# Graph neighbour max-pooling, linear layer, ReLU, residual and row normalisation

A Trainium2 kernel in raw Bass, and a series of changes to it. Each change is traced through the code, then its result is given.

The kernel walks groups of 1024 graph rows as a software pipeline of eight tiles of 128 rows, with a Python prologue, a `Fori` loop and an epilogue built by `run`. The scalar engine marks edges in `code`, the vector engine lists up to 25 neighbours per row, and the tensor engine ranks and sorts the rows by degree. Pool gathers neighbour rows into `nbr` and `over`, the vector engine takes their maximum, and the tensor engine brings the result back to row order and applies the linear layer. Stages lag one another by `AHEAD`, `RLAG` and `FLAG` steps. Explicit semaphores, counted by group and tile, order producers and consumers, and `s_const` counts Pool's progress through the constants that it writes at the start.

## The inputs

The reference program's inputs, by name, type and shape:

~~~text
x: float32 [8, 2048, 256]
adj: int32 [8, 2048, 2048]
L0_gnn_W: float32 [512, 256]
L0_gnn_b: float32 [256]
~~~

## The kernel

This version passes the check below.

~~~python
from contextlib import ExitStack
import concourse.bass as bass
from concourse import mybir
F32 = mybir.dt.float32
F16 = mybir.dt.float16
BF16 = mybir.dt.bfloat16
I32 = mybir.dt.int32
U32 = mybir.dt.uint32
U16 = mybir.dt.uint16
U8 = mybir.dt.uint8
ALU = mybir.AluOpType
ACT = mybir.ActivationFunctionType
AX = mybir.AxisListType
P = 128
S = 25
TOP = 32
NZ = 4
ROUNDS = 3
FAST = 8 * ROUNDS
CH = 256
TG = 8
G = TG * P
HB = TG // 2
AHEAD = 4
RLAG = TG + AHEAD
FLAG = RLAG + TG
ORDER = [4, 0, 7, 1, 6, 2, 5, 3]
BIG = ORDER.index(0)
NGB = 4
NMB = 2
MAIN = 12
OVF = S - MAIN
BASE = 4
DCAP = S + 1
NC = DCAP + 1
SKIP = float(1 << 20)
LOWEST = -3.4028235e38
EPS = 1e-5
COUNTS = list(range(4, MAIN + 1))
def build(nc, x, adj, W, b, out):
    NB, N, C = x.shape
    OUT = W.shape[1]
    NG = NB * N // G
    NCH = N // CH
    KC = C // P
    assert N == 2048 and N % G == 0 and C == OUT == 256 and G % 512 == 0 and NG > 4
    adj_v = adj.rearrange("b n m -> (b n) m").rearrange("(g p t) m -> g t p m", p=P, t=TG)
    x_rows = x.rearrange("b n c -> (b n) c")
    x_v = x_rows.rearrange("(g p h t) c -> g h p t c", p=P, h=2, t=HB)
    out_v = out.rearrange("b n c -> (b n) c").rearrange("(g p h t) c -> g h p t c", p=P, h=2, t=HB)
    W_v = W.rearrange("(k p) n -> p k n", p=P)
    with ExitStack() as ctx:
        def sb(name, shape, dt):
            return ctx.enter_context(nc.sbuf_tensor(name, shape, dt))
        def psum(name, shape, dt):
            return ctx.enter_context(nc.psum_tensor(name, shape, dt))
        def sem(name):
            return ctx.enter_context(nc.semaphore(name))
        score_of = sb("score_of", [P, N], F16)
        chunk_base = sb("chunk_base", [P, NCH, 8], F16)
        column_of = sb("column_of", [P, G], F16)
        place_of = sb("place_of", [P, TG], F32)
        class_deg = sb("class_deg", [P, NC], F16)
        table_end = sb("table_end", [P, NG], F32)
        ones = sb("ones", [P, P], F16)
        ident = sb("ident", [P, P], F16)
        before = sb("before", [P, P], F16)
        onesf = sb("onesf", [P, P], F32)
        identf = sb("identf", [P, P], F32)
        zeros = sb("zeros", [P, 1], F32)
        eps = sb("eps", [P, 1], F32)
        w_sb = sb("w_sb", [P, 2 * KC, OUT], F32)
        b_sb = sb("b_sb", [1, OUT], F32)
        adj_sb = sb("adj_sb", [P, NMB, N], I32)
        code = sb("code", [P, TG, N], U16)
        code_bytes = code[:].bitcast(U8).rearrange("p t (n two) -> p t n two", two=2)
        first = sb("first", [P, 2, NCH, 8], F16)
        chunk_of = sb("chunk_of", [P, 2, NCH, 8], F16)
        cand = sb("cand", [P, TG, NCH, 8], F16)
        rest = sb("rest", [P, 2, NCH * 8], F16)
        top = sb("top", [P, TG, TOP], F16)
        total = sb("total", [P, TG], F32)
        count = sb("count", [P, TG], F32)
        whole = sb("whole", [P, N], F16)
        crowded = sb("crowded", [P, TG + 1], F16)
        crowded_i = sb("crowded_i", [1, TG + 1], I32)
        found = sb("found", [P, TG, FAST], F16)
        deg = sb("deg", [P, TG], F16)
        inclass = sb("inclass", [P, TG, NC], F16)
        above = sb("above", [P, TG, NC], F16)
        above_sum = sb("above_sum", [P, NC], F16)
        picked = sb("picked", [P, TG, NC], F32)
        pos = sb("pos", [P, TG], F32)
        to_sorted = sb("to_sorted", [P, TG, G], F16)
        missing = sb("missing", [P, TG, S], F32)
        minus = sb("minus", [P, TG, S], F32)
        lists = sb("lists", [P, TG, S + 1], I32)
        floor = sb("floor", [P, TG], F32)
        posdiag = sb("posdiag", [P, TG, P], F16)
        posrow = sb("posrow", [P, G], F16)
        from_sorted = sb("from_sorted", [P, 2, G], F32)
        nbr = [sb(f"nbr{i}", [P, MAIN, C], F32) for i in range(NGB)]
        over = [sb(f"over{i}", [P, OVF, C], F32) for i in range(2)]
        agg = sb("agg", [P, 2, C], F32)
        agg_over = sb("agg_over", [P, C], F32)
        aggT = sb("aggT", [P, KC, G], F32)
        x_sb = [sb(f"x_sb{h}", [P, HB, C], F32) for h in range(2)]
        xT = sb("xT", [P, KC, P], F32)
        stats = sb("stats", [P, 6], F32)
        meanvar = sb("meanvar", [P, NZ, 2], F32)
        sd = sb("sd", [P, NZ, 1], F32)
        rstd = sb("rstd", [P, NZ, 1], F32)
        shift = sb("shift", [P, NZ, 1], F32)
        y_sb = [sb(f"y_sb{h}", [P, HB, OUT], F32) for h in range(2)]
        ps_agg = psum("ps_agg", [P, KC, G], F32)
        ps_y = psum("ps_y", [P, 512], F32)
        ps_xT = psum("ps_xT", [P, 512], F32)
        ps_rank = psum("ps_rank", [P, 512], F32)
        ps_pos = psum("ps_pos", [P, 512], F32)
        xT_ps = ps_xT[:, 0:C].rearrange("p (k m) -> p k m", k=KC)
        crowd_ps = ps_pos[0:1, 0:TG + 1]
        place_ps = ps_rank[:, 0:TG * NC].rearrange("p (t c) -> p t c", t=TG)
        list_ps = ps_rank[:, 0:TG * (S + 1)].rearrange("p (t s) -> p t s", t=TG)
        s_const = sem("s_const")
        s_ident = sem("s_ident")
        s_w = sem("s_w")
        s_adj = [sem(f"s_adj{i}") for i in range(NMB)]
        s_x = [sem(f"s_x{h}") for h in range(2)]
        s_store = [sem(f"s_store{h}") for h in range(2)]
        s_blank = sem("s_blank")
        s_mask = sem("s_mask")
        s_zero = sem("s_zero")
        s_aggT = sem("s_aggT")
        s_xT = sem("s_xT")
        s_sd = sem("s_sd")
        s_posrow = sem("s_posrow")
        s_over_zero = sem("s_over_zero")
        s_first = sem("s_first")
        s_chunk = sem("s_chunk")
        s_cand = sem("s_cand")
        s_top = sem("s_top")
        s_rest = sem("s_rest")
        s_crowd = sem("s_crowd")
        s_crowd_i = sem("s_crowd_i")
        s_redo = sem("s_redo")
        s_deg = sem("s_deg")
        s_top_deg = sem("s_top_deg")
        s_class = sem("s_class")
        s_pos = sem("s_pos")
        s_perm = sem("s_perm")
        s_list = sem("s_list")
        s_diag = sem("s_diag")
        s_back = sem("s_back")
        s_max = sem("s_max")
        s_over = sem("s_over")
        s_agg = sem("s_agg")
        s_z = sem("s_z")
        s_stats = sem("s_stats")
        s_mv = sem("s_mv")
        s_rstd = sem("s_rstd")
        s_y = sem("s_y")
        s_crowd_mm = sem("s_crowd_mm")
        s_rank_mm = sem("s_rank_mm")
        s_list_mm = sem("s_list_mm")
        s_pos_mm = sem("s_pos_mm")
        s_back_mm = sem("s_back_mm")
        s_xT_mm = sem("s_xT_mm")
        s_y_mm = sem("s_y_mm")
        s_gather = [sem(f"s_gather{i}") for i in range(NGB)]
        s_over_in = [sem(f"s_over_in{i}") for i in range(2)]
        NH = G // 512
        REDO = 2 * (TOP // 8)
        PARTS = {0: (0, TG - AHEAD + 1), AHEAD - 1: (TG - AHEAD + 1, TG)}
        FIRST = [a for a, _ in PARTS.values()]
        BODIES = (TG - 1 + FLAG + 4) // TG
        def others(t):
            return t - (t > BIG)
        def wait(eng, s, value):
            if not isinstance(value, int) or value > 0:
                eng.wait_ge(s, value)
        def hold(eng, s, value):
            if not isinstance(value, int):
                value = eng.to_reg(value)
            eng.wait_ge(s_const, 2)
            wait(eng, s, value)
        def live(g):
            return not isinstance(g, int) or 0 <= g < NG
        def lagged(k, i, lag):
            d, t = divmod(i - lag, TG)
            return k + d, t
        def run(eng, body):
            for k in range(BODIES):
                body(k)
            with eng.Fori(BODIES, NG) as k:
                body(k)
            for k in range(NG, NG + BODIES):
                body(k)
        def due(k, i, step):
            d, at = divmod(step, TG)
            return k - d if i == at and live(k - d) else None
        block = ctx.enter_context(nc.Block())
        @block.sync
        def _(sp):
            sp.dma_start(w_sb[:], W_v).then_inc(s_w, 16)
            sp.dma_start(b_sb[:], b.rearrange("(a n) -> a n", a=1)).then_inc(s_w, 16)
            def load_adj(g):
                for t in range(TG):
                    wait(sp, s_mask, g * TG + t + 1 - NMB)
                    sp.dma_start(adj_sb[:, t % NMB, :], adj_v[g, t]).then_inc(s_adj[t % NMB], 16)
            load_adj(0)
            with sp.Fori(1, NG) as g:
                load_adj(g)
        @block.gpsimd
        def _(pool):
            def blank(t):
                pool.iota(code[:, t, :], [[0, NCH], [-1, CH]], base=CH - 1, channel_multiplier=0,
                          allow_small_or_imprecise_dtypes=True).then_inc(s_blank, 1)
            pool.memset(zeros[:], 0.0)
            pool.memset(eps[:], EPS)
            pool.memset(ones[:], 1.0).then_inc(s_const, 1)
            pool.wait_ge(s_const, 1)
            pool.affine_select(out=ident[:], in_=ones[:], compare_op=ALU.is_equal, fill=0.0, base=0,
                               pattern=[[-1, P]], channel_multiplier=1).then_inc(s_const, 1)
            blank(0)
            blank(1)
            pool.iota(chunk_base[:], [[-CH, NCH], [0, 8]], base=N - CH, channel_multiplier=0,
                      allow_small_or_imprecise_dtypes=True)
            pool.iota(class_deg[:], [[-1, NC]], base=DCAP, channel_multiplier=0,
                      allow_small_or_imprecise_dtypes=True)
            pool.iota(table_end[:], [[N, NB], [0, NG // NB]], base=N, channel_multiplier=0,
                      allow_small_or_imprecise_dtypes=True)
            pool.affine_select(out=before[:], in_=ones[:], compare_op=ALU.is_gt, fill=0.0, base=0,
                               pattern=[[1, P]], channel_multiplier=-1).then_inc(s_const, 1)
            blank(2)
            blank(3)
            pool.iota(column_of[:], [[1, G]], base=0, channel_multiplier=0,
                      allow_small_or_imprecise_dtypes=True)
            for t, o in enumerate(ORDER):
                pool.iota(place_of[:, t:t + 1], [[0, 1]], base=o * P, channel_multiplier=1,
                          allow_small_or_imprecise_dtypes=True)
            for t in range(4, TG):
                blank(t)
            pool.iota(score_of[:], [[-1, N]], base=N, channel_multiplier=0,
                      allow_small_or_imprecise_dtypes=True)
            pool.memset(onesf[:], 1.0)
            pool.memset(over[0][:], 0.0)
            pool.memset(over[1][:], 0.0).then_inc(s_const, 1)
            def gather(dst, t, slot, s):
                pool.indirect_dma_start(
                    out=dst, out_offset=None, in_=x_rows,
                    in_offset=bass.IndirectOffsetOnAxis(ap=lists[:, t, slot:slot + 1], axis=0),
                    bounds_check=NB * N - 1, oob_is_err=False).then_inc(s, 16)
            def main_slots(t, slot, degree):
                if slot == MAIN:
                    return
                with pool.If(degree > slot):
                    gather(nbr[t % NGB][:, slot, :], t, slot, s_gather[t % NGB])
                    main_slots(t, slot + 1, degree)
                with pool.Else():
                    pool.inc_swdge_sem([s_gather[t % NGB]], [16 * (MAIN - slot)])
            def over_slots(t, slot, degree):
                o = over[t != BIG]
                s = s_over_in[t != BIG]
                gather(o[:, slot - MAIN, :], t, slot, s)
                if slot + 1 < S:
                    with pool.If(degree > slot + 1):
                        over_slots(t, slot + 1, degree)
                    with pool.Else():
                        pool.inc_swdge_sem([s], [16 * (S - slot - 1)])
            def gathers(g):
                for t in range(TG):
                    if t in FIRST:
                        hold(pool, s_list, 3 * (len(PARTS) * g + FIRST.index(t) + 1))
                    degree = pool.value_load(lists[0:1, t, S:S + 1], min_val=0, max_val=DCAP)
                    hold(pool, s_zero, g * TG + t + 1)
                    for slot in range(BASE):
                        gather(nbr[t % NGB][:, slot, :], t, slot, s_gather[t % NGB])
                    main_slots(t, BASE, degree)
                    with pool.If(degree > MAIN):
                        if t == BIG:
                            hold(pool, s_over_zero, g)
                        elif t > 0:
                            hold(pool, s_over, 3 * (g * TG + t - (t - 1 == BIG)))
                        else:
                            hold(pool, s_over, 3 * g * TG)
                        over_slots(t, MAIN, degree)
                        if t != BIG:
                            hold(pool, s_over_in[1], 16 * OVF * (g * (TG - 1) + others(t) + 1))
                    with pool.Else():
                        pool.inc_swdge_sem([s_over_in[t != BIG]], [16 * OVF])
            gathers(0)
            with pool.Fori(1, NG) as g:
                gathers(g)
        @block.scalar
        def _(act):
            act.wait_ge(s_const, 1)
            act.activation(sd[:, 0, :], eps[:], ACT.Sqrt).then_inc(s_sd, 1)
            def load_x(g, h, used):
                wait(act, s_z, used)
                act.dma_start(x_sb[h][:], x_v[g, h]).then_inc(s_x[h], 16)
            def store_y(g, h):
                act.wait_ge(s_y, g * TG + HB * (h + 1))
                act.dma_start(out_v[g, h], y_sb[h][:]).then_inc(s_store[h], 16)
            def make_mask(g, t):
                u = g * TG + t
                act.wait_ge(s_adj[t % NMB], 16 * (g * (TG // NMB) + t // NMB + 1))
                if isinstance(g, int) and g == 0:
                    act.wait_ge(s_blank, t + 1)
                wait(act, s_redo, REDO * (g * TG + t + 1 - TG))
                act.activation(code_bytes[:, t, :, 1], adj_sb[:, t % NMB, :].bitcast(U32),
                               ACT.Sign, accum_out=total[:, t:t + 1]).then_inc(s_mask, 1)
            def copy_posrow(g):
                for n in range(NH):
                    act.wait_ge(s_pos_mm, g * NH + n + 1)
                    if n == 0:
                        wait(act, s_back, g * TG)
                    act.activation(posrow[:, n * 512:(n + 1) * 512], ps_pos[:], ACT.Copy).then_inc(s_posrow, 1)
            def copy_aggT(g):
                act.wait_ge(s_back_mm, (g + 1) * TG)
                wait(act, s_y_mm, g * TG)
                for c in range(KC):
                    act.activation(aggT[:, c, :], ps_agg[:, c, :], ACT.Copy).then_inc(s_aggT, 1)
            def copy_xT(g, t):
                u = g * TG + t
                act.wait_ge(s_xT_mm, u + 1)
                wait(act, s_y_mm, u)
                act.activation(xT[:], xT_ps, ACT.Copy).then_inc(s_xT, 1)
            def clear(g, t):
                wait(act, s_max, g * TG + t + 1 - NGB)
                act.activation(nbr[t % NGB][:], zeros[:].unsqueeze(2).to_broadcast([P, MAIN, C]),
                               ACT.Copy).then_inc(s_zero, 1)
            def clear_over(g):
                act.wait_ge(s_over, 3 * (g * TG + BIG + 1))
                act.activation(over[0][:], zeros[:].unsqueeze(2).to_broadcast([P, OVF, C]),
                               ACT.Copy).then_inc(s_over_zero, 1)
            def deviation(g, t):
                act.wait_ge(s_mv, g * TG + t + 1)
                act.activation(sd[:, t % NZ, :], meanvar[:, t % NZ, 1:2], ACT.Sqrt,
                               bias=eps[:]).then_inc(s_sd, 1)
            def normalise(g, t):
                u = g * TG + t
                act.wait_ge(s_rstd, 2 * (u + 1))
                act.activation(y_sb[t // HB][:, t % HB, :], y_sb[t // HB][:, t % HB, :], ACT.Identity,
                               bias=shift[:, t % NZ, :], scale=rstd[:, t % NZ, :]).then_inc(s_y, 1)
            def body(k):
                for i in range(TG):
                    g = due(k, i, FLAG)
                    if g is not None:
                        copy_aggT(g)
                    for stage, lag in ((deviation, FLAG + 2), (copy_xT, FLAG), (normalise, FLAG + 3)):
                        g, t = lagged(k, i, lag)
                        if live(g):
                            stage(g, t)
                    g = due(k, i, RLAG - 1)
                    if g is not None:
                        copy_posrow(g)
                    if live(k) and i < TG - 1:
                        make_mask(k, i + 1 if i else 0)
                    for h in range(2):
                        g = due(k, i, FLAG - 3 + h * HB)
                        if g is not None:
                            load_x(g, h, (g - 1) * TG + (h + 1) * HB)
                        g = due(k, i, FLAG + 3 + (h + 1) * HB)
                        if g is not None:
                            store_y(g, h)
                    g, t = lagged(k, i, RLAG - NGB)
                    if live(g):
                        clear(g, t)
                    if i == 0 and live(k):
                        make_mask(k, 1)
                    g = due(k, i, RLAG + BIG + 1)
                    if g is not None:
                        clear_over(g)
            act.wait_ge(s_sd, 1)
            run(act, body)
            for h in range(2):
                act.wait_ge(s_store[h], 16 * NG)
        @block.tensor
        def _(pe):
            pe.wait_ge(s_const, 4)
            pe.wait_ge(s_ident, 1)
            pe.wait_ge(s_w, 32)
            def crowd(g):
                pe.wait_ge(s_crowd, 4 * (g + 1))
                wait(pe, s_posrow, NH * g)
                pe.matmul(crowd_ps, ones[:, 0:1], crowded[:], start=True, stop=True).then_inc(s_crowd_mm, 1)
            def rank(g):
                pe.wait_ge(s_class, 3 * (g + 1))
                wait(pe, s_list, 3 * len(PARTS) * g)
                for t in range(TG):
                    pe.matmul(place_ps[:, t, :], before[:], inclass[:, t, :], start=True, stop=False)
                    for e in range(t):
                        pe.matmul(place_ps[:, t, :], ones[:], inclass[:, e, :], start=False, stop=False)
                    mm = pe.matmul(place_ps[:, t, :], ones[:], above_sum[:], start=False, stop=True)
                mm.then_inc(s_rank_mm, 1)
            def sort_lists(g):
                pe.wait_ge(s_perm, g + 1)
                pe.wait_ge(s_top_deg, g + 1)
                for o in range(TG):
                    for t in range(TG):
                        mm = pe.matmul(list_ps[:, o, :], to_sorted[:, t, ORDER[o] * P:(ORDER[o] + 1) * P],
                                       top[:, t, 0:S + 1], start=(t == 0), stop=(t == TG - 1))
                mm.then_inc(s_list_mm, 1)
            def pos_rows(g, n):
                pe.wait_ge(s_diag, g + 1)
                wait(pe, s_posrow, g * NH + n)
                pe.matmul(ps_pos[:], ones[:], posdiag[:, 4 * n:4 * n + 4, :],
                          start=True, stop=True).then_inc(s_pos_mm, 1)
            def bring_back(g, t):
                u = g * TG + t
                if t == 0:
                    wait(pe, s_aggT, KC * g)
                pe.wait_ge(s_agg, u + 1)
                pe.wait_ge(s_back, u + 1)
                for c in range(KC):
                    for n in range(NH):
                        mm = pe.matmul(ps_agg[:, c, n * 512:(n + 1) * 512], agg[:, t % 2, c * P:(c + 1) * P],
                                       from_sorted[:, t % 2, n * 512:(n + 1) * 512],
                                       start=(t == 0), stop=(t == TG - 1))
                mm.then_inc(s_back_mm, 1)
            def linear(g, t):
                u = g * TG + t
                wait(pe, s_z, u)
                y = ps_y[:, 0:OUT]
                pe.matmul(y, onesf[0:1, :], b_sb[:], start=True, stop=False)
                if t == 0:
                    pe.wait_ge(s_aggT, KC * (g + 1))
                for c in range(KC):
                    pe.matmul(y, aggT[:, c, t * P:(t + 1) * P], w_sb[:, KC + c, :], start=False, stop=False)
                pe.wait_ge(s_xT, u + 1)
                for c in range(KC):
                    mm = pe.matmul(y, xT[:, c, :], w_sb[:, c, :], start=False, stop=(c == KC - 1))
                mm.then_inc(s_y_mm, 1)
            def transpose_x(g, t):
                pe.wait_ge(s_x[t // HB], 16 * (g + 1))
                wait(pe, s_xT, g * TG + t)
                for c in range(KC):
                    mm = pe.transpose(xT_ps[:, c, :], x_sb[t // HB][:, t % HB, c * P:(c + 1) * P], identf[:])
                mm.then_inc(s_xT_mm, 1)
            def body(k):
                for i in range(TG):
                    if i == 0 and live(k - 1):
                        sort_lists(k - 1)
                    g = due(k, i, RLAG - 1)
                    if g is not None:
                        pe.wait_ge(s_crowd_i, g + 1)
                        for n in range(NH):
                            pos_rows(g, n)
                    for stage, lag in ((transpose_x, FLAG - 1), (linear, FLAG), (bring_back, RLAG)):
                        if i == TG - 1 and stage is linear and live(k):
                            rank(k)
                        g, t = lagged(k, i, lag)
                        if live(g):
                            stage(g, t)
                    if i == TG - 1 and live(k):
                        crowd(k)
            run(pe, body)
        @block.vector
        def _(dve):
            dve.wait_ge(s_const, 2)
            dve.tensor_copy(identf[:], ident[:]).then_inc(s_ident, 1)
            def chunk(g, t, c):
                u = g * TG + t
                if c == 0:
                    hold(dve, s_mask, u + 1)
                ins = dve.max(first[:, t % 2, c, :], code[:, t, c * CH:(c + 1) * CH])
                if c == NCH - 1:
                    ins.then_inc(s_first, 1)
            def candidates(g, t, n):
                u = g * TG + t
                if n == 0:
                    dve.wait_ge(s_first, u + 1)
                    dve.scalar_tensor_tensor(out=chunk_of[:, t % 2], in0=first[:, t % 2], scalar=float(CH),
                                             in1=chunk_base[:], op0=ALU.is_ge, op1=ALU.mult).then_inc(s_chunk, 1)
                else:
                    dve.wait_ge(s_chunk, u + 1)
                    dve.scalar_tensor_tensor(out=cand[:, t], in0=first[:, t % 2], scalar=float(1 - CH),
                                             in1=chunk_of[:, t % 2], op0=ALU.add, op1=ALU.add).then_inc(s_cand, 1)
            def top_step(g, t, n):
                u = g * TG + t
                r = n // 2
                src = rest[:, (r - 1) % 2, :] if r else cand[:, t].rearrange("p c e -> p (c e)")
                best = top[:, t, 8 * r:8 * r + 8]
                if n % 2 == 0:
                    if r == 0:
                        hold(dve, s_cand, u + 1)
                    else:
                        hold(dve, s_rest, (ROUNDS - 1) * u + r)
                    dve.max(best, src).then_inc(s_top, 1)
                else:
                    hold(dve, s_top, ROUNDS * u + r + 1)
                    dve.match_replace(rest[:, r % 2, :], best, src, 0.0).then_inc(s_rest, 1)
            def count_crowded(g, n):
                if n == 0:
                    dve.wait_ge(s_top, ROUNDS * (g + 1) * TG)
                    dve.tensor_scalar(found[:], top[:, :, 0:FAST], 0.0, None, ALU.is_gt).then_inc(s_crowd, 1)
                elif n == 1:
                    dve.wait_ge(s_crowd, 4 * g + 1)
                    dve.tensor_reduce(count[:], found[:], AX.X, ALU.add).then_inc(s_crowd, 1)
                elif n == 2:
                    dve.wait_ge(s_crowd, 4 * g + 2)
                    dve.tensor_tensor(crowded[:, 0:TG], total[:], count[:], ALU.subtract).then_inc(s_crowd, 1)
                else:
                    dve.wait_ge(s_crowd, 4 * g + 3)
                    dve.tensor_reduce(crowded[:, TG:TG + 1], crowded[:, 0:TG], AX.X, ALU.max).then_inc(s_crowd, 1)
            def search_again(g, t):
                n = g * TG * REDO + t * REDO
                dve.scalar_tensor_tensor(out=whole[:], in0=code[:, t, :], scalar=float(CH), in1=score_of[:],
                                         op0=ALU.is_ge, op1=ALU.mult).then_inc(s_redo, 1)
                n = n + 1
                hold(dve, s_redo, n)
                for r in range(TOP // 8):
                    best = top[:, t, 8 * r:8 * r + 8]
                    dve.max(best, whole[:]).then_inc(s_redo, 1)
                    n = n + 1
                    hold(dve, s_redo, n)
                    if r < TOP // 8 - 1:
                        dve.match_replace(whole[:], best, whole[:], 0.0).then_inc(s_redo, 1)
                        n = n + 1
                        hold(dve, s_redo, n)
            def search_crowded(g):
                hold(dve, s_crowd_i, g + 1)
                any_crowded = dve.value_load(crowded_i[0:1, TG:TG + 1], min_val=0, max_val=P * N)
                with dve.If(any_crowded > 0):
                    for t in range(TG):
                        tile_crowded = dve.value_load(crowded_i[0:1, t:t + 1], min_val=0, max_val=P * N)
                        with dve.If(tile_crowded > 0):
                            search_again(g, t)
                        with dve.Else():
                            dve.sem_inc(s_redo, REDO)
                with dve.Else():
                    dve.sem_inc(s_redo, TG * REDO)
            def cap_degrees(g):
                dve.wait_ge(s_mask, (g + 1) * TG)
                dve.tensor_scalar(deg[:], total[:], float(DCAP), None, ALU.min).then_inc(s_deg, 1)
            def classes(g, n):
                if n == 0:
                    dve.wait_ge(s_deg, g + 1)
                    d = deg[:].unsqueeze(2).to_broadcast([P, TG, NC])
                    c = class_deg[:].unsqueeze(1).to_broadcast([P, TG, NC])
                    dve.tensor_tensor(above[:], d, c, ALU.is_gt).then_inc(s_class, 1)
                    dve.tensor_tensor(inclass[:], d, c, ALU.is_equal).then_inc(s_class, 1)
                else:
                    dve.wait_ge(s_class, 3 * g + 2)
                    with nc.allow_low_precision(reason="counts up to TG"):
                        dve.tensor_reduce(above_sum[:], above[:].rearrange("p t c -> p c t"), AX.X,
                                          ALU.add).then_inc(s_class, 1)
            def file_degrees(g):
                dve.wait_ge(s_redo, REDO * (g + 1) * TG)
                dve.tensor_copy(top[:, :, S], deg[:]).then_inc(s_top_deg, 1)
            def places(g, n):
                if n == 0:
                    if isinstance(g, int) and g == 0:
                        dve.wait_ge(s_const, 4)
                    dve.wait_ge(s_rank_mm, g + 1)
                    dve.tensor_tensor(picked[:], inclass[:], place_ps, ALU.mult).then_inc(s_pos, 1)
                else:
                    dve.wait_ge(s_pos, 2 * g + 1)
                    dve.tensor_reduce(pos[:], picked[:], AX.X, ALU.add).then_inc(s_pos, 1)
            def sort_onehots(g):
                dve.wait_ge(s_pos, 2 * g + 2)
                for t in range(TG):
                    ins = dve.tensor_scalar(to_sorted[:, t, :], column_of[:], pos[:, t:t + 1], None, ALU.is_equal)
                ins.then_inc(s_perm, 1)
            def write_lists(g, a, e):
                n = 3 * (len(PARTS) * g + FIRST.index(a))
                dve.wait_ge(s_list_mm, g + 1)
                dve.tensor_scalar(missing[:, a:e, :], list_ps[:, a:e, 0:S], 0.0, SKIP, ALU.is_le, ALU.mult).then_inc(s_list, 1)
                wait(dve, s_agg, (g - 1) * TG + e)
                dve.tensor_scalar(floor[:, a:e], list_ps[:, a:e, S], float(S), LOWEST, ALU.is_gt, ALU.mult)
                dve.tensor_copy(lists[:, a:e, S], list_ps[:, a:e, S])
                dve.wait_ge(s_list, n + 1)
                dve.scalar_tensor_tensor(out=minus[:, a:e, :], in0=list_ps[:, a:e, 0:S], scalar=-1.0,
                                         in1=missing[:, a:e, :], op0=ALU.mult, op1=ALU.add).then_inc(s_list, 1)
                dve.wait_ge(s_list, n + 2)
                dve.tensor_scalar(lists[:, a:e, 0:S], minus[:, a:e, :], table_end[:, bass.ds(g, 1)], None,
                                  ALU.add).then_inc(s_list, 1)
            def diagonals(g):
                wait(dve, s_pos_mm, NH * g)
                dve.tensor_tensor(posdiag[:], ident[:].unsqueeze(1).to_broadcast([P, TG, P]),
                                  pos[:].unsqueeze(2).to_broadcast([P, TG, P]), ALU.mult).then_inc(s_diag, 1)
            def back_onehots(g, t):
                if t == 0:
                    dve.wait_ge(s_posrow, NH * (g + 1))
                wait(dve, s_back_mm, g * TG + t - 1)
                dve.tensor_scalar(from_sorted[:, t % 2, :], posrow[:], place_of[:, t:t + 1], None,
                                  ALU.is_equal).then_inc(s_back, 1)
            def slots_max(out, buf, n):
                return dve.tensor_reduce(out, buf[:, 0:n, :].rearrange("p s c -> p c s"), AX.X, ALU.max)
            def load_degree(g, t):
                return dve.value_load(lists[0:1, t, S:S + 1], min_val=0, max_val=DCAP)
            def main_max(g, t, counts, degree):
                if len(counts) == 1:
                    dve.wait_ge(s_gather[t % NGB], 16 * MAIN * (g * (TG // NGB) + t // NGB + 1))
                    slots_max(agg[:, t % 2, :], nbr[t % NGB], counts[0]).then_inc(s_max, 1)
                    return
                m = len(counts) // 2
                with dve.If(degree > counts[m - 1]):
                    main_max(g, t, counts[m:], degree)
                with dve.Else():
                    main_max(g, t, counts[:m], degree)
            def over_max(g, t, n):
                u = g * TG + t
                o = over[t != BIG]
                a = agg[:, t % 2, :]
                slots_max(agg_over[:], o, n).then_inc(s_over, 1)
                hold(dve, s_over, 3 * u + 1)
                if t == BIG:
                    dve.sem_inc(s_over, 1)
                else:
                    dve.memset(o[:, 0:n, :], 0.0).then_inc(s_over, 1)
                dve.tensor_tensor(a, a, agg_over[:], ALU.max).then_inc(s_over, 1)
                hold(dve, s_over, 3 * u + 3)
            def tile_max(g, t, degree):
                u = g * TG + t
                hold(dve, s_back_mm, u - 1)
                with dve.If(degree > MAIN):
                    main_max(g, t, [MAIN], degree)
                    hold(dve, s_over_in[t != BIG], 16 * OVF * (g + 1 if t == BIG else g * (TG - 1) + others(t) + 1))
                    hold(dve, s_max, u + 1)
                    with dve.If(degree > MAIN + 8):
                        over_max(g, t, OVF)
                    with dve.Else():
                        over_max(g, t, 8)
                with dve.Else():
                    main_max(g, t, COUNTS, degree)
                    dve.sem_inc(s_over, 3)
            def tile_floor(g, t):
                u = g * TG + t
                dve.wait_ge(s_max, u + 1)
                dve.tensor_scalar(agg[:, t % 2, :], agg[:, t % 2, :], floor[:, t:t + 1], None,
                                  ALU.max).then_inc(s_agg, 1)
            def residual(g, t):
                u = g * TG + t
                wait(dve, s_y, u + 1 - NZ)
                if t % HB == 0:
                    wait(dve, s_store[t // HB], 16 * g)
                dve.wait_ge(s_x[t // HB], 16 * (g + 1))
                dve.wait_ge(s_y_mm, u + 1)
                dve.scalar_tensor_tensor(out=y_sb[t // HB][:, t % HB, :], in0=ps_y[:, 0:OUT], scalar=0.0,
                                         in1=x_sb[t // HB][:, t % HB, :], op0=ALU.max, op1=ALU.add).then_inc(s_z, 1)
            def statistics(g, t):
                dve.wait_ge(s_z, g * TG + t + 1)
                dve.bn_stats(stats[:], y_sb[t // HB][:, t % HB, :]).then_inc(s_stats, 1)
            def aggregate(g, t):
                hold(dve, s_stats, g * TG + t + 1)
                dve.bn_aggr(meanvar[:, t % NZ, :], stats[:]).then_inc(s_mv, 1)
            def scale(g, t):
                dve.wait_ge(s_sd, g * TG + t + 2)
                dve.reciprocal(rstd[:, t % NZ, :], sd[:, t % NZ, :]).then_inc(s_rstd, 1)
            def shift_of(g, t):
                dve.wait_ge(s_rstd, 2 * (g * TG + t) + 1)
                dve.scalar_tensor_tensor(out=shift[:, t % NZ, :], in0=meanvar[:, t % NZ, 0:1], scalar=-1.0,
                                         in1=rstd[:, t % NZ, :], op0=ALU.mult, op1=ALU.mult).then_inc(s_rstd, 1)
            def do(stage, step, *more):
                if live(step[0]):
                    return stage(*step, *more)
            def first_step(k):
                x, e = (k, 0), lagged(k, 0, RLAG)
                z, v = lagged(k, 0, FLAG + 1), lagged(k, 0, FLAG + 2)
                ranked = live(k - 1)
                if ranked:
                    dve.wait_ge(s_crowd_mm, k)
                    dve.tensor_copy(crowded_i[:], crowd_ps).then_inc(s_crowd_i, 1)
                do(back_onehots, e)
                if ranked:
                    search_crowded(k - 1)
                    file_degrees(k - 1)
                do(scale, v)
                degree = do(load_degree, e)
                do(residual, z)
                do(shift_of, v)
                do(tile_max, e, degree)
                do(statistics, z)
                do(tile_floor, e)
                do(chunk, x, 0)
                do(aggregate, z)
                do(chunk, x, 1)
                do(chunk, x, 2)
                if ranked:
                    write_lists(k - 1, *PARTS[0])
                for c in range(3, NCH):
                    do(chunk, x, c)
                if isinstance(k, int) and k == 0:
                    dve.wait_ge(s_const, 3)
            def middle_step(k, i):
                x, b, e = (k, i), (k, i - 1), lagged(k, i, RLAG)
                z, v = lagged(k, i, FLAG + 1), lagged(k, i, FLAG + 2)
                do(chunk, x, 0)
                do(candidates, b, 0)
                do(chunk, x, 1)
                do(candidates, b, 1)
                if i == 1 and live(k):
                    wait(dve, s_list_mm, k)
                    dve.memset(top[:, :, FAST:S], 0.0)
                do(back_onehots, e)
                do(residual, z)
                do(chunk, x, 2)
                degree = do(load_degree, e)
                do(chunk, x, 3)
                do(tile_max, e, degree)
                do(top_step, b, 0)
                do(chunk, x, 4)
                do(top_step, b, 1)
                do(tile_floor, e)
                do(top_step, b, 2)
                do(scale, v)
                do(top_step, b, 3)
                do(statistics, z)
                do(shift_of, v)
                do(chunk, x, 5)
                do(top_step, b, 4)
                do(aggregate, z)
                for c in range(6, NCH):
                    do(chunk, x, c)
                if i in PARTS and live(k - 1):
                    write_lists(k - 1, *PARTS[i])
                g = due(k, i, RLAG - 2)
                if g is not None:
                    diagonals(g)
            def last_step(k):
                x, b, e = (k, TG - 1), (k, TG - 2), lagged(k, TG - 1, RLAG)
                z, v = lagged(k, TG - 1, FLAG + 1), lagged(k, TG - 1, FLAG + 2)
                do(chunk, x, 0)
                if live(k):
                    cap_degrees(k)
                do(candidates, b, 0)
                if live(k):
                    classes(k, 0)
                do(candidates, b, 1)
                do(back_onehots, e)
                if live(k):
                    classes(k, 1)
                do(residual, z)
                do(chunk, x, 1)
                degree = do(load_degree, e)
                do(chunk, x, 2)
                do(chunk, x, 3)
                do(tile_max, e, degree)
                do(top_step, b, 0)
                do(chunk, x, 4)
                do(top_step, b, 1)
                do(tile_floor, e)
                do(top_step, b, 2)
                do(chunk, x, 5)
                do(top_step, b, 3)
                do(chunk, x, 6)
                do(top_step, b, 4)
                do(chunk, x, 7)
                do(candidates, x, 0)
                do(scale, v)
                do(candidates, x, 1)
                do(statistics, z)
                do(top_step, x, 0)
                if live(k):
                    places(k, 0)
                do(top_step, x, 1)
                do(shift_of, v)
                if live(k):
                    places(k, 1)
                do(top_step, x, 2)
                do(aggregate, z)
                do(top_step, x, 3)
                if live(k):
                    sort_onehots(k)
                do(top_step, x, 4)
                for n in range(4):
                    if live(k):
                        count_crowded(k, n)
            def body(k):
                first_step(k)
                for i in range(1, TG - 1):
                    middle_step(k, i)
                last_step(k)
            run(dve, body)
_INS = ["x", "adj", "L0_gnn_W", "L0_gnn_b"]
def kernel(**inputs):
    import numpy as _np
    import concourse.bacc as _bacc
    from concourse import mybir as _mybir
    from concourse.bass_utils import run_bass_kernel_spmd as _run
    nc = _bacc.Bacc("TRN2", target_bir_lowering=False, num_devices=1)
    arrays, args = {}, []
    for name in _INS:
        a = _np.ascontiguousarray(inputs[name])
        arrays[f"in_{name}"] = a
        args.append(nc.dram_tensor(f"in_{name}", a.shape, _mybir.dt.from_np(a.dtype), kind="ExternalInput").ap())
    out = nc.dram_tensor("out", inputs["x"].shape, F32, kind="ExternalOutput").ap()
    build(nc, *args, out)
    r = _run(nc, [arrays], core_ids=[0])
    return r.results[0]["out"]
~~~

## The check

Each version is built for the chip and then run in the instruction-level simulator with its race detector on. The run must end, and the outputs must be finite and agree with the reference within bounds. A version can fail by a data race (a PSUM bank conflict among them), a semaphore race, a deadlock, NaN or inf, wrong values, a read of memory that it has not written, or a refusal by the build. The simulator fills memory that was never written with NaN and refuses most reads of bytes that still belong to an earlier tile.

## Change 1, to the kernel above

~~~diff
--- before.py
+++ after.py
@@ -377,7 +377,7 @@
                 act.wait_ge(s_store[h], 16 * NG)
         @block.tensor
         def _(pe):
-            pe.wait_ge(s_const, 4)
+            pe.wait_ge(s_const, 3)
             pe.wait_ge(s_ident, 1)
             pe.wait_ge(s_w, 32)
             def crowd(g):
~~~

The tensor engine's opening wait on s_const is lowered from 4 to 3, so its work may begin before the last pool constants are written. Two things are to be checked: whether the memset of onesf is ordered before the first matmul in linear that reads it, and whether ones and before are complete at count 3, ahead of their reads in crowd and rank.

The memset of `onesf` carries no increment. It stands in front of the memset of `over[1]`, which carries the fourth increment of `s_const`. The Trainium skill (GPSIMD Engine Reference) lets a Pool instruction complete only when all eight cores are done, and each core works strictly in order, so count 4 means that `onesf` is written. The vector engine waits for 4 in `places(0, 0)`, ahead of `sort_onehots(0)` and its `s_perm` 1. The tensor engine waits for `s_perm` 1 in `sort_lists(0)` at step 8, and `linear(0, 0)` comes at step FLAG = 20. The bias matmul therefore reads a finished `onesf`.

In Pool's program order the memset of `ones` gives count 1, the select into `ident` gives 2 and the select into `before` gives 3. Count 3 can be reached only with all three complete. `rank(0)` reads `before` and `ones`, and `crowd(0)` reads `ones`, both behind the opening wait for 3. Both constants are finished when they are read.

Verdict: it passes the check.

Result: the version passed the check.

## Change 2, on top of change 1

~~~diff
--- before.py
+++ after.py
@@ -21,7 +21,7 @@
 TG = 8
 G = TG * P
 HB = TG // 2
-AHEAD = 4
+AHEAD = 5
 RLAG = TG + AHEAD
 FLAG = RLAG + TG
 ORDER = [4, 0, 7, 1, 6, 2, 5, 3]
@@ -236,15 +236,15 @@
             pool.iota(column_of[:], [[1, G]], base=0, channel_multiplier=0,
                       allow_small_or_imprecise_dtypes=True)
             for t, o in enumerate(ORDER):
-                pool.iota(place_of[:, t:t + 1], [[0, 1]], base=o * P, channel_multiplier=1,
-                          allow_small_or_imprecise_dtypes=True)
-            for t in range(4, TG):
-                blank(t)
+                ins = pool.iota(place_of[:, t:t + 1], [[0, 1]], base=o * P, channel_multiplier=1,
+                                allow_small_or_imprecise_dtypes=True)
+            ins.then_inc(s_const, 1)
             pool.iota(score_of[:], [[-1, N]], base=N, channel_multiplier=0,
                       allow_small_or_imprecise_dtypes=True)
             pool.memset(onesf[:], 1.0)
             pool.memset(over[0][:], 0.0)
             pool.memset(over[1][:], 0.0).then_inc(s_const, 1)
+            pool.wait_ge(s_const, 5)
             def gather(dst, t, slot, s):
                 pool.indirect_dma_start(
                     out=dst, out_offset=None, in_=x_rows,
@@ -347,7 +347,7 @@
                     g = due(k, i, FLAG)
                     if g is not None:
                         copy_aggT(g)
-                    for stage, lag in ((deviation, FLAG + 2), (copy_xT, FLAG), (normalise, FLAG + 3)):
+                    for stage, lag in ((copy_xT, FLAG), (deviation, FLAG + 2), (normalise, FLAG + 3)):
                         g, t = lagged(k, i, lag)
                         if live(g):
                             stage(g, t)
@@ -422,6 +422,8 @@
                 u = g * TG + t
                 wait(pe, s_z, u)
                 y = ps_y[:, 0:OUT]
+                if isinstance(g, int) and g == 0 and t == 0:
+                    pe.wait_ge(s_const, 5)
                 pe.matmul(y, onesf[0:1, :], b_sb[:], start=True, stop=False)
                 if t == 0:
                     pe.wait_ge(s_aggT, KC * (g + 1))
@@ -519,6 +521,8 @@
                         n = n + 1
                         hold(dve, s_redo, n)
             def search_crowded(g):
+                if isinstance(g, int) and g == 0:
+                    dve.wait_ge(s_const, 5)
                 hold(dve, s_crowd_i, g + 1)
                 any_crowded = dve.value_load(crowded_i[0:1, TG:TG + 1], min_val=0, max_val=P * N)
                 with dve.If(any_crowded > 0):
~~~

AHEAD becomes 5, an s_const increment on the last place_of iota takes the place of the blank loop after it, waits for 5 are added, and copy_xT moves ahead of deviation. Two things are to be checked: whether the lists and buffers keep their order under the new RLAG, FLAG and PARTS, and whether s_blank receives every increment that make_mask waits for.

With AHEAD = 5, RLAG is 13, FLAG is 21 and `PARTS` is {0: (0, 4), 4: (4, 8)}. In `first_step(k)` the tile at lag 13 is (k-2, 3). Its `tile_floor` comes before `write_lists(k - 1, 0, 4)`, whose wait asks `s_agg` for (k-2)*8+4. In the middle step 4 the tile is (k-2, 7) and the wait asks for (k-2)*8+8. `lists` and `floor` keep their order.

Only `blank` adds to `s_blank`, and the calls left are `blank(0)` to `blank(3)`: four increments. For group 0 `make_mask` waits for `t + 1`, so `make_mask(0, 4)` asks for 5. The scalar engine stops there with `s_mask` at 4.

`chunk(0, 4, 0)` holds for `s_mask` 5, so the vector engine never reaches `classes`, and `rank(0)` on the tensor engine lacks `s_class` 3. The sync engine needs `s_mask` 5 before it loads tile 6. Pool has left its setup and holds for `s_list` 3, which `write_lists` would give. Every engine waits, and no `blank` remains to be issued.

Verdict: it deadlocks.

Result: the version deadlocked.

~~~text
DeadlockException: Deadlock detected!
simulate(): machine quiescent with 48 timeline(s) still parked — deadlock:
  core 0 I-171: parked on SemWait { wait: SyncWait { sync_type: semaphore, id: 130, ant_name: Some("s_list"), wait_mode: sem_ge_imm, wait_value: Some(3), wait_reg: None }, receive_overhead_ns: 8 }
  core 0 I-3402: parked on DeviceAcquire { device: Engine { engine: Activation, component: WAIT_STAGE }, role: OTHER, parts: DeviceParts { mask: 65535, mode: 0 } }
  core 0 I-3402: parked on SemWait { wait: SyncWait { sync_type: semaphore, id: 109, ant_name: Some("s_blank"), wait_mode: sem_ge_imm, wait_value: Some(5), wait_reg: None }, receive_overhead_ns: 8 }
  core 0 I-3404: parked on DeviceAcquire { device: Engine { engine: Activation, component: WAIT_STAGE }, role: OTHER, parts: DeviceParts { mask: 65535, mode: 0 } }
[cut]
~~~

## Change 3, on top of change 1

~~~diff
--- before.py
+++ after.py
@@ -231,20 +231,20 @@
                       allow_small_or_imprecise_dtypes=True)
             pool.affine_select(out=before[:], in_=ones[:], compare_op=ALU.is_gt, fill=0.0, base=0,
                                pattern=[[1, P]], channel_multiplier=-1).then_inc(s_const, 1)
-            blank(2)
-            blank(3)
+            for t in range(2, TG):
+                blank(t)
             pool.iota(column_of[:], [[1, G]], base=0, channel_multiplier=0,
                       allow_small_or_imprecise_dtypes=True)
             for t, o in enumerate(ORDER):
-                pool.iota(place_of[:, t:t + 1], [[0, 1]], base=o * P, channel_multiplier=1,
-                          allow_small_or_imprecise_dtypes=True)
-            for t in range(4, TG):
-                blank(t)
+                ins = pool.iota(place_of[:, t:t + 1], [[0, 1]], base=o * P, channel_multiplier=1,
+                                allow_small_or_imprecise_dtypes=True)
+            ins.then_inc(s_const, 1)
             pool.iota(score_of[:], [[-1, N]], base=N, channel_multiplier=0,
                       allow_small_or_imprecise_dtypes=True)
             pool.memset(onesf[:], 1.0)
             pool.memset(over[0][:], 0.0)
             pool.memset(over[1][:], 0.0).then_inc(s_const, 1)
+            pool.wait_ge(s_const, 5)
             def gather(dst, t, slot, s):
                 pool.indirect_dma_start(
                     out=dst, out_offset=None, in_=x_rows,
@@ -422,6 +422,8 @@
                 u = g * TG + t
                 wait(pe, s_z, u)
                 y = ps_y[:, 0:OUT]
+                if isinstance(g, int) and g == 0 and t == 0:
+                    pe.wait_ge(s_const, 5)
                 pe.matmul(y, onesf[0:1, :], b_sb[:], start=True, stop=False)
                 if t == 0:
                     pe.wait_ge(s_aggT, KC * (g + 1))
@@ -519,6 +521,8 @@
                         n = n + 1
                         hold(dve, s_redo, n)
             def search_crowded(g):
+                if isinstance(g, int) and g == 0:
+                    dve.wait_ge(s_const, 5)
                 hold(dve, s_crowd_i, g + 1)
                 any_crowded = dve.value_load(crowded_i[0:1, TG:TG + 1], min_val=0, max_val=P * N)
                 with dve.If(any_crowded > 0):
~~~

All remaining blank calls move ahead of column_of, the last place_of iota now increments s_const, and pool, linear and search_crowded wait for 5. Two things are to be checked: whether count 4 stands for finished column_of and place_of where places waits for it, and whether every reader of score_of, onesf and over is ordered behind count 5.

The increments of `s_const` are now `ones` 1, `ident` 2, `before` 3, the last `place_of` iota 4 and the memset of `over[1]` 5. Pool's cores work strictly in order, and an instruction completes when all eight are done, so count 4 also covers `column_of` and the seven earlier `place_of` iotas. `places(0, 0)` waits for 4 on the vector engine. `sort_onehots(0)`, which reads `column_of`, and `back_onehots`, which reads `place_of`, come after it on the same queue. All eight `blank` calls remain, so `make_mask(0, 7)` gets `s_blank` 8.

`score_of`, `onesf` and both `over` memsets are covered by count 5. `score_of` is read only in `search_again`, behind the wait in `search_crowded(0)`. `onesf` is read by the bias matmul of `linear`, and the wait for 5 stands before the first one. Pool waits for 5 before any gather into `over`, and `over_max` waits for those gathers through `s_over_in`. Pool's setup waits only for count 1, so 5 is always reached.

Verdict: it passes the check.

Result: the version passed the check.

## Change 4, on top of change 1

~~~diff
--- before.py
+++ after.py
@@ -240,11 +240,13 @@
                           allow_small_or_imprecise_dtypes=True)
             for t in range(4, TG):
                 blank(t)
+            pool.sem_inc(s_const, 1)
             pool.iota(score_of[:], [[-1, N]], base=N, channel_multiplier=0,
                       allow_small_or_imprecise_dtypes=True)
             pool.memset(onesf[:], 1.0)
             pool.memset(over[0][:], 0.0)
             pool.memset(over[1][:], 0.0).then_inc(s_const, 1)
+            pool.wait_ge(s_const, 5)
             def gather(dst, t, slot, s):
                 pool.indirect_dma_start(
                     out=dst, out_offset=None, in_=x_rows,
@@ -347,7 +349,7 @@
                     g = due(k, i, FLAG)
                     if g is not None:
                         copy_aggT(g)
-                    for stage, lag in ((deviation, FLAG + 2), (copy_xT, FLAG), (normalise, FLAG + 3)):
+                    for stage, lag in ((copy_xT, FLAG), (deviation, FLAG + 2), (normalise, FLAG + 3)):
                         g, t = lagged(k, i, lag)
                         if live(g):
                             stage(g, t)
@@ -422,6 +424,8 @@
                 u = g * TG + t
                 wait(pe, s_z, u)
                 y = ps_y[:, 0:OUT]
+                if isinstance(g, int) and g == 0 and t == 0:
+                    pe.wait_ge(s_const, 5)
                 pe.matmul(y, onesf[0:1, :], b_sb[:], start=True, stop=False)
                 if t == 0:
                     pe.wait_ge(s_aggT, KC * (g + 1))
@@ -519,6 +523,8 @@
                         n = n + 1
                         hold(dve, s_redo, n)
             def search_crowded(g):
+                if isinstance(g, int) and g == 0:
+                    dve.wait_ge(s_const, 5)
                 hold(dve, s_crowd_i, g + 1)
                 any_crowded = dve.value_load(crowded_i[0:1, TG:TG + 1], min_val=0, max_val=P * N)
                 with dve.If(any_crowded > 0):
~~~

A pool.sem_inc on s_const follows the blank loop, waits for 5 are added in pool, linear and search_crowded, and copy_xT runs before deviation. Two things are to be checked: whether column_of and place_of are written when the count that places waits for is reached, and whether copy_xT placed before deviation leaves no cycle of waits among the scalar, vector and tensor engines.

`sort_onehots` reads `column_of` and `back_onehots` reads `place_of`. Both are written before `blank(7)`, whose `s_blank` 8 `make_mask(0, 7)` awaits, and `chunk(0, 7, 0)` holds for that mask ahead of `places(0, 0)`. The two constants are written in time, but count 4 is not what shows it.

`pool.sem_inc(s_const, 1)` runs on the sequencer. The Trainium skill (PSUM — Partial Sum Buffer) says that such an increment waits only for earlier instructions to be dispatched, not completed. The one wait ahead of it, `pool.wait_ge(s_const, 1)`, orders it after `ones` alone. The select into `ident` should give the second count, but `ones` and the `sem_inc` can make 2 as well. `dve.wait_ge(s_const, 2)`, which guards the copy of `ident` into `identf`, can be met by either update.

`copy_xT` of tile u needs `transpose_x` of u and `linear` of u-1, and `deviation` of u-2 needs `aggregate` of u-2, all one step earlier. Their exchange makes no cycle. The ambiguous wait is a semaphore race.

Verdict: it fails with a semaphore race.

Result: the version failed with a semaphore race.

~~~text
SemaphoreRace: Pool (I-167) increments semaphore 100:s_const from 3 to 4 and is not ordered after DVE (I-5105)'s wait for it >= 2, which can be met by Pool (I-145) (incremented it to 2) and also by this update: on hardware the wait may pass after either.
~~~

## Change 5, on top of change 3

~~~diff
--- before.py
+++ after.py
@@ -244,7 +244,6 @@
             pool.memset(onesf[:], 1.0)
             pool.memset(over[0][:], 0.0)
             pool.memset(over[1][:], 0.0).then_inc(s_const, 1)
-            pool.wait_ge(s_const, 5)
             def gather(dst, t, slot, s):
                 pool.indirect_dma_start(
                     out=dst, out_offset=None, in_=x_rows,
@@ -347,7 +346,7 @@
                     g = due(k, i, FLAG)
                     if g is not None:
                         copy_aggT(g)
-                    for stage, lag in ((deviation, FLAG + 2), (copy_xT, FLAG), (normalise, FLAG + 3)):
+                    for stage, lag in ((copy_xT, FLAG), (deviation, FLAG + 2), (normalise, FLAG + 3)):
                         g, t = lagged(k, i, lag)
                         if live(g):
                             stage(g, t)
@@ -377,7 +376,7 @@
                 act.wait_ge(s_store[h], 16 * NG)
         @block.tensor
         def _(pe):
-            pe.wait_ge(s_const, 3)
+            pe.wait_ge(s_const, 4)
             pe.wait_ge(s_ident, 1)
             pe.wait_ge(s_w, 32)
             def crowd(g):
~~~

The pool engine's wait for s_const 5 before the gathers is removed, copy_xT runs before deviation, and the tensor engine's opening wait rises to 4. Two things are to be checked: whether the memsets of over are still ordered before the gathers in over_slots, and whether copy_xT's waits on s_xT_mm and s_y_mm can be met before deviation of that step runs.

Count 5 of `s_const` comes from the memset of `over[1]`. Pool's cores work strictly in order, so `over[0]` is written by then too. In `first_step(1)` the vector engine waits for 5 in `search_crowded(0)`, and only later in that step does `write_lists(0, 0, 5)` raise `s_list` to 3. `gathers(0)` holds Pool for `s_list` 3 at tile 0, ahead of every `over_slots`. The memsets stay ordered before the gathers through the vector engine. The opening wait for 4 is met by the last `place_of` iota.

Let tile u reach `copy_xT` in scalar step s = u + 20. It needs `transpose_x` of u and `linear` of u-1, both in the tensor engine's step s-1. That `linear` needs `residual` of u-2 in vector step s-1, which needs `linear` of u-2 and `normalise` of u-6, from steps s-2 and s-3. The `deviation` of step s serves tile u-2 and is awaited by `scale` in vector step s. Nothing that `copy_xT` waits for depends on it, so its waits can be met.

Verdict: it passes the check.

Result: the version passed the check.
